# A change to a kernel

A Trainium2 kernel in raw Bass. Each change is traced through the code before it is run; then its result is given, and at the end why.

## The inputs

From the reference program:

~~~python
kernel_name = 'mk_gps_d2_gnn_r16_2b2e33'
~~~

The reference program's inputs, by name, type and shape:

~~~text
x: float32 [3125, 256]
src: int32 [100000]
dst: int32 [100000]
edge_attr_64: float32 [100000, 64]
L0_gnn_Wq: float32 [256, 256]
L0_gnn_Wk: float32 [256, 256]
L0_gnn_Wv: float32 [256, 256]
L0_gnn_W1: float32 [64, 256]
L0_gnn_b1: float32 [256]
L0_gnn_W2: float32 [256, 8]
L0_gnn_b2: float32 [8]
L0_gnn_Wo: float32 [256, 256]
L0_gnn_bo: float32 [256]
L0_mix_w_qkv: float32 [256, 768]
L0_mix_b_qkv: float32 [768]
L0_mix_kln_g: float32 [32]
L0_mix_kln_b: float32 [32]
L0_mix_vln_g: float32 [32]
L0_mix_vln_b: float32 [32]
L0_mix_w1: float32 [256, 256]
L0_mix_b1: float32 [256]
L0_mix_w2: float32 [256, 256]
L0_mix_b2: float32 [256]
L0_ffn_gate_w: float32 [256, 8]
L0_ffn_gate_b: float32 [8]
L0_ffn_w1: float32 [8, 256, 1024]
L0_ffn_b1: float32 [8, 1024]
L0_ffn_w2: float32 [8, 1024, 256]
L0_ffn_b2: float32 [8, 256]
L1_gnn_W1: float32 [256, 256]
L1_gnn_W2: float32 [256, 256]
L1_gnn_b: float32 [256]
L1_mix_Wqkv: float32 [768, 256]
L1_mix_ln1_g: float32 [256]
L1_mix_ln1_b: float32 [256]
L1_mix_W1: float32 [256, 256]
L1_mix_b1: float32 [256]
L1_mix_W2: float32 [256, 256]
L1_mix_b2: float32 [256]
L1_mix_ln2_g: float32 [256]
L1_mix_ln2_b: float32 [256]
L1_ffn_attention_mask: float32 [8, 1, 1, 256]
L1_ffn_wr: float32 [256, 1]
L1_ffn_br: float32 [1]
L1_ffn_w1: float32 [256, 1024]
L1_ffn_b1: float32 [1024]
L1_ffn_w2: float32 [1024, 256]
L1_ffn_b2: float32 [256]
~~~

## The kernel

This version passes the check below. Parts that the changes do not touch are left out, as marked.

~~~python
from contextlib import ExitStack
import concourse.bass as bass
from concourse import mybir
F32 = mybir.dt.float32
BF16 = mybir.dt.bfloat16
F32R = mybir.dt.float32r
I32 = mybir.dt.int32
U16 = mybir.dt.uint16
ALU = mybir.AluOpType
ACT = mybir.ActivationFunctionType
AX_X = mybir.AxisListType.X
N, E, D, H, FE = 3125, 100000, 256, 8, 64
HD = D // H
P = 128
RT = 125
# ... lines 16 to 27 left out
KC = D // P
RW = D + H
PP, PK = 98, 8
# ... lines 31 to 49 left out
EXPERTS, FF = 8, 1024
CAP = -(-5 * N // (4 * EXPERTS))
CAPR = 500
FC = FF // P
# ... lines 54 to 58 left out
class Kept:
    def __init__(self, kept):
        self.kept = kept
def stage(nc, s):
    ctx = ExitStack()
    def sb(name, shape, dt=F32):
        return ctx.enter_context(nc.sbuf_tensor(f"{s}_{name}", shape, dt))
    def ps(name, cols=512):
        return ctx.enter_context(nc.psum_tensor(f"{s}_{name}", [P, cols], F32))
    used = []
    def sem(name, kept=None):
        if kept is not None:
            return kept.enter_context(nc.semaphore(f"{s}_{name}"))
        used.append(ctx.enter_context(nc.semaphore(f"{s}_{name}")))
        return used[-1]
# ... lines 74 to 85 left out
def prepare(nc, K, I):
    ctx, sb, ps, sem = stage(nc, "prep")
    with ctx:
# ... lines 89 to 107 left out
        count = sb("count", [PP, PK])
# ... lines 109 to 152 left out
        cut = sem("cut")
        found_in = [sem(f"found_in{g}", kept=K.kept) for g in range(NG)]
# ... lines 155 to 158 left out
        def _(sp):
            sp.dma_start(dst_i[:], I["dst"].rearrange(e3, p=PP)).then_inc(dst_in, 16)
            for a, b in ((1, PP - 1), (PP - 1, PP)):
                sp.dma_start(prev_i[a:b, :], I["dst"][a * W - 1:b * W - 1].rearrange(e3, p=b - a)).then_inc(dst_in, 16)
            sp.dma_start(prev_i[0:1, 1:W], I["dst"][0:W - 1].rearrange(e3, p=1)).then_inc(dst_in, 16)
# ... lines 164 to 178 left out
            sp.dma_start(K.src_t[:, 0:ET], I["src"]).then_inc(src_in, 16)
# ... lines 180 to 187 left out
        def _(act):
            act.wait_ge(zeroed, 1)
            act.wait_ge(dst_in, 64)
            act.dma_start(K.qc_d.rearrange("(i p) d -> p i d", p=P),
                          zero[:].unsqueeze(1).to_broadcast([P, QR // P, 3 * D])).then_inc(zero_out, 16)
# ... lines 193 to 368 left out
def load_chunks(sp, dst, src, done):
    sp.dma_start(dst, src.rearrange("(c p) n -> p c n", p=P)).then_inc(done, 16)
def load_cols(sp, dst, src, done):
    for c in range(src.shape[0] // P):
        sp.dma_start(dst[:, c:c + 1], src[c * P:(c + 1) * P].rearrange("(p o) -> p o", o=1)).then_inc(done, 16)
def slot_tiles(i, u):
    return i - (u > 0)
class Norm:
    def __init__(self, K, sb, ps, sem):
        self.K = K
        self.eps = sb("ln_eps", [RT, 1])
        self.xn = [sb(f"ln_xn{u}", [RT, D]) for u in range(UN)]
        self.xt = [sb(f"ln_xt{u}", [P, KC, RT]) for u in range(UN)]
        self.stats = sb("ln_stats", [RT, NT, 6])
        self.mv = sb("ln_mv", [RT, NT, 2])
        self.dev = sb("ln_dev", [RT, NT])
        self.rdev = sb("ln_rdev", [RT, NT])
        self.psT = [ps(f"ln_psT{b}") for b in range(2)]
        self.eps_set = sem("ln_eps_set")
        self.step = sem("ln_step")
        self.dev_ready = sem("ln_dev_ready")
        self.xn_ready = sem("ln_xn_ready")
        self.turned = sem("ln_turned")
        self.xt_ready = sem("ln_xt_ready")
    def dve_deviations(self, dve):
        dve.memset(self.eps[:], EPS).then_inc(self.eps_set, 1)
        with dve.Fori(0, NG) as g:
            for u in range(UN):
                i = g * UN + u
                dve.bn_stats(self.stats[:, bass.ds(i, 1), :].rearrange("p o s -> p (o s)"),
                             self.K.x[:, bass.ds(i, 1), :].rearrange("p o d -> p (o d)")).then_inc(self.step, 1)
# ... lines 400 to 448 left out
def node_tables(nc, K, I):
    ctx, sb, ps, sem = stage(nc, "tab")
    with ctx:
# ... lines 452 to 482 left out
        w_in = sem("w_in")
# ... lines 484 to 496 left out
        q_out = [sem(f"q_out{u}", kept=K.kept) for u in range(UN)]
# ... lines 498 to 512 left out
        def _(sp):
# ... lines 514 to 530 left out
            def store(g, again):
                for u in range(UN):
                    i = g * UN + u
                    sp.wait_ge(kv_taken, i + 1)
                    sp.dma_start(K.kv_d[bass.ds(i * RT, RT), :], kvrow[RING[u]][:]).then_inc(kv_out[RING[u]], 16)
# ... lines 536 to 545 left out
        def _(pool):
# ... lines 547 to 559 left out
            pool.tensor_tensor(bres[:].rearrange("p (h d) -> p h d", d=HD), bias.rearrange("p (h d) -> p h d", d=HD),
                               bmean[:].unsqueeze(2).to_broadcast([1, 2 * H, HD]), ALU.subtract).then_inc(bias_cut, 1)
# ... lines 562 to 572 left out
            def affine(g, i, u, again):
# ... lines 574 to 576 left out
                for t in range(2):
                    pool.tensor_tensor(sca[:, t * H:(t + 1) * H, :], nrm[RING[u]][:, t * H:(t + 1) * H, :],
                                       gam[:, t:t + 1, :].to_broadcast([RT, H, HD]), ALU.mult).then_inc(sca_ready, 1)
# ... lines 580 to 582 left out
                for t in range(2):
                    pool.tensor_tensor(kvn[RING[u]][:, t * D:(t + 1) * D].rearrange("p (h d) -> p h d", h=H),
                                       sca[:, t * H:(t + 1) * H, :],
                                       bet[:, t:t + 1, :].to_broadcast([RT, H, HD]), ALU.add).then_inc(kvn_ready, 1)
# ... lines 587 to 594 left out
        def _(dve):
# ... lines 596 to 605 left out
            def invert(g, i, u, again):
# ... lines 607 to 611 left out
                dve.tensor_tensor(nrm[RING[u]][:], psM[RING[u]][0:RT, :].rearrange("p (h d) -> p h d", d=HD),
                                  hrdev[:].unsqueeze(2).to_broadcast([RT, 2 * H, HD]), ALU.mult).then_inc(nrm_ready, 1)
# ... lines 614 to 626 left out
            def lowest(g, i, u, again):
                if again:
                    dve.wait_ge(q_out[u], 16 * g)
                dve.tensor_copy(qidx[u][:], K.place[:, bass.ds(i, 1)]).then_inc(q_placed, 1)
# ... lines 631 to 722 left out
def edge_attention(nc, K, I):
    ctx, sb, ps, sem = stage(nc, "edge")
    with ctx:
        SW = 7 * H
        NW = 2
        w1 = sb("w1", [P, D])
# ... lines 729 to 731 left out
        b2 = sb("b2", [P, 1])
# ... lines 733 to 762 left out
        both = sb("both", [RT, D])
# ... lines 764 to 773 left out
        rows_in = [[sem(f"rows_in{p}{q}", kept=K.kept) for q in range(NQ)] for p in range(2)]
# ... lines 775 to 816 left out
        def _(sp):
            def load_windows(X, s):
# ... lines 819 to 821 left out
                for t in range(QT):
                    sp.dma_start(qw[:, s, t, :], K.qc_d[bass.ds(at[t], P), :], cond=at[1] < NARROW).then_inc(qw_in[s], 16)
# ... lines 824 to 833 left out
            for half in range(2):
                sp.dma_start(w1[half * FE:(half + 1) * FE, :], I["L0_gnn_W1"]).then_inc(w1_in, 16)
# ... lines 836 to 900 left out
        def _(pool):
# ... lines 902 to 904 left out
            def add_biases(it):
                if isinstance(it, int) and it == 0:
                    pool.wait_ge(obias_in, 32)
                    pool.tensor_tensor(both[:], obias[:, 0, :], obias[:, 1, :], ALU.add).then_inc(both_ready, 1)
                    pool.wait_ge(both_ready, 1)
                xi = K.x[:, bass.ds(it, 1), :].rearrange("p o d -> p (o d)")
                pool.tensor_tensor(xi, xi, both[:], ALU.add).then_inc(biased, 1)
# ... lines 912 to 930 left out
        def _(dve):
            def indices(G, p):
                dve.tensor_copy(idx[p][:], K.src_t[:, bass.ds(G * GT, GT)]).then_inc(idx_ready, 1)
            def slot_marks(X, s, g):
# ... lines 935 to 937 left out
                dve.tensor_tensor(slots[s % 2][:], sgb[h][:, (s % 2) * QT * EW:(s % 2 + 1) * QT * EW],
                                  K.rowb[:].to_broadcast([P, QT * EW]), ALU.is_equal).then_inc(slots_ready, 1)
# ... lines 940 to 961 left out
            def less_max(G):
                dve.wait_ge(gmx_ready, G + 1)
                dve.tensor_tensor(st[:], st[:], gmx[:], ALU.subtract).then_inc(dif_ready, 1)
                dve.tensor_copy(K.mfirst[:, bass.ds(G, 1)], gmx[:, 0:1]).then_inc(max_kept, 1)
                dve.tensor_copy(K.mlast[:, bass.ds(G, 1)], fmx[:, EW - 1:EW]).then_inc(max_kept, 1)
            def mix_values(it):
                dve.wait_ge(mix_mm, 4 * it + 2)
                dve.tensor_tensor(mr[:], ps_m[:, 0:KC * RT].rearrange("p (c n) -> p c n", c=KC),
                                  K.xt[:, :, bass.ds(it * RT, RT)], ALU.add).then_inc(mix_dve, 1)
# ... lines 971 to 992 left out
            def turn(it):
                for p in group_parts(it):
                    G = 2 * it + p
                    more = there(G + 1, EG)
                    for q in range(NQ):
# ... lines 998 to 1008 left out
                        dve.tensor_tensor(vals[q % 2][:, :, 0:D].rearrange("e t (h d) -> e t h d", h=H),
                                          kv[p][:, q * QT:(q + 1) * QT, D:2 * D].rearrange("e t (h d) -> e t h d", h=H),
                                          exg[:, q * QT * H:(q + 1) * QT * H].rearrange("e (t h) -> e t h", t=QT)
                                          .unsqueeze(3).to_broadcast([EW, QT, H, HD]), ALU.mult).then_inc(vals_ready, 1)
# ... lines 1013 to 1033 left out
        def _(act):
            act.wait_ge(w1_in, W1_IN)
            def hidden(G, half, k):
# ... lines 1037 to 1039 left out
                act.activation(hid[:, c, :, par, :], ps_h[n % 2][:].rearrange("p (b e) -> p b e", b=4),
                               ACT.Relu, bias=b1[:, c:c + 1]).then_inc(hid_ready, 1)
            def scores(G):
                act.wait_ge(st_done, G + 1)
                wait(act, ex_ready, G)
                act.activation(st[:], ps_s[:, 0:EW], ACT.Identity, bias=b2[:]).then_inc(st_ready, 1)
# ... lines 1046 to 1121 left out
        def _(pe):
            pe.wait_ge(w1_in, W1_IN)
            def hidden(G, half, k):
# ... lines 1125 to 1129 left out
                pe.matmul(ps_h[n % 2][:], w1[par * FE:(par + 1) * FE, c * P:(c + 1) * P],
# ... lines 1131 to 1162 left out
            def mix_query(it):
# ... lines 1164 to 1166 left out
                for co in range(KC):
                    for c in range(KC):
                        m = pe.matmul(ps_m[:, co * RT:(co + 1) * RT], mwq[:, c, co * P:(co + 1) * P],
                                      K.xt[:, c, bass.ds(it * RT, RT)], start=c == 0, stop=c == KC - 1)
# ... lines 1171 to 1248 left out
def join_attention(nc, K, I):
    ctx, sb, ps, sem = stage(nc, "join")
    with ctx:
# ... lines 1252 to 1288 left out
        kept = sem("kept")
# ... lines 1290 to 1300 left out
        bidx_in = sem("bidx_in", kept=K.kept)
        base_in = sem("base_in", kept=K.kept)
# ... lines 1303 to 1308 left out
        base_out = sem("base_out", kept=K.kept)
        row_in = [sem(f"row_in{g}", kept=K.kept) for g in range(NG)]
# ... lines 1311 to 1316 left out
        block = ctx.enter_context(nc.Block())
        @block.sync
        def _(sp):
            sp.dma_start(K.mfirst_d, K.mfirst[:]).then_inc(kept, 16)
            sp.dma_start(K.mlast_d, K.mlast[:]).then_inc(kept, 16)
# ... lines 1322 to 1325 left out
            sp.wait_ge(kept, 32)
            for dst, src in ((first, K.mfirst_d), (last, K.mlast_d)):
                sp.dma_start(dst[:].rearrange("h (t g) -> h t g", t=GT), src.rearrange("(t h) g -> h t g", h=H)).then_inc(t_in, 16)
# ... lines 1329 to 1358 left out
        def _(dve):
# ... lines 1360 to 1416 left out
            for k in range(EK):
                dve.tensor_tensor(rhs[:, k, 0:D].rearrange("p (h d) -> p h d", h=H),
                                  edge0[:, k, 0:D].rearrange("p (h d) -> p h d", h=H),
                                  K.join[:, k, 0:H].unsqueeze(2).to_broadcast([EP, H, HD]), ALU.mult).then_inc(rhs_ready, 1)
# ... lines 1421 to 1425 left out
            for k in range(EK):
                dve.wait_ge(joined, k + 1)
                J = psS[k % 3][0:EP, :]
                dve.tensor_tensor(base[:, k, 0:D].rearrange("p (h d) -> p h d", h=H),
                                  base[:, k, 0:D].rearrange("p (h d) -> p h d", h=H),
                                  J[:, RW:JW].unsqueeze(2).to_broadcast([EP, H, HD]), ALU.mult).then_inc(scaled, 1)
# ... lines 1432 to 1434 left out
            def mean(i):
# ... lines 1436 to 1444 left out
                dve.scalar_tensor_tensor(out=outn[b][:].rearrange("p (h d) -> p h d", h=H),
                                         in0=row[:, i, 0:D].rearrange("p (h d) -> p h d", h=H), scalar=K.has[:, i:i + 1],
                                         in1=rden[b][:].unsqueeze(2).to_broadcast([RT, H, HD]),
# ... lines 1448 to 1471 left out
        def _(pe):
# ... lines 1473 to 1498 left out
                    pe.wait_ge(x_ready, i - 1)
                for c in range(KC):
                    m = pe.matmul(psO[i % 2][0:RT, 0:D], outt[i % 2][:, c, :], wo[:, c, :], start=c == 0, stop=c == KC - 1)
                m.then_inc(out_done, 1)
            pe.wait_ge(wo_in, 16)
            for i in range(NT + 1):
                if i < NT:
# ... lines 1506 to 1512 stand in the diff
        gb = sb("gb", [RT, EXPERTS])
        zero = sb("zero", [RT, 4, D])
        xall = sb("xall", [RT, NT, D])
        eps = sb("eps", [RT, 1])
        stats = sb("stats", [RT, NT, 6])
        mv = sb("mv", [RT, NT, 2])
        dev = sb("dev", [RT, NT])
        rdev = sb("rdev", [RT, NT])
        xt = [sb(f"xt{u}", [P, KC, RT]) for u in range(UN)]
        TE = [RT, NT, EXPERTS]
        logit = sb("logit", TE)
        power = sb("power", TE)
        GE = [RT, UN, EXPERTS]
# ... lines 1526 to 1529 left out
        EG_ = [RT, EXPERTS, UN]
# ... lines 1531 to 1535 left out
        base = sb("base", [RT, EXPERTS])
# ... lines 1537 to 1540 left out
        kept = sb("kept", [RT, NT])
# ... lines 1542 to 1548 left out
        w_in = sem("w_in")
# ... lines 1550 to 1566 left out
        placed = sem("placed", kept=K.kept)
        block = ctx.enter_context(nc.Block())
        flat = "p e i -> p (e i)"
        W = EXPERTS * UN
        @block.sync
        def _(sp):
            load_chunks(sp, gw[:], I["L0_ffn_gate_w"], w_in)
            sp.dma_start(gb[:], bcast_row(I["L0_ffn_gate_b"], RT)).then_inc(w_in, 16)
# ... lines 1575 to 1580 stand in the diff
            pool.iota(eid_i[:], [[0, UN], [1, EXPERTS]], base=-EXPERTS, channel_multiplier=0).then_inc(consts, 1)
            pool.memset(keep[:], 1.0).then_inc(consts, 1)
            pool.memset(base[:], 0.0).then_inc(consts, 1)
            pool.wait_ge(consts, 4)
            pool.memset(keep[:, :, 0:1], 0.0).then_inc(consts, 1)
            pool.wait_ge(zeroed, 16 * EXPERTS)
            for g in range(NG):
                pool.wait_ge(routed, g + 1)
                pool.nop(nofuse=True)
                for i in range(g * UN, (g + 1) * UN):
                    pool.indirect_dma_start(K.ebuf_d, bass.IndirectOffsetOnAxis(ap=place[:, i:i + 1], axis=0), xall[:, i, :], None,
                                            bounds_check=EXPERTS * CAPR - 1, oob_is_err=False).then_inc(placed, 16)
            pool.wait_ge(placed, 16 * NT)
        @block.vector
        def _(dve):
# ... lines 1596 to 1617 left out
            def keep_logits(g):
                for i in range(g * UN, (g + 1) * UN):
                    dve.wait_ge(l_done, i + 1)
                    dve.tensor_tensor(logit[:, i, :], psL[i % 2][0:RT, 0:EXPERTS], gb[:], ALU.add).then_inc(l_ready, 1)
            def route(g):
# ... lines 1623 to 1626 left out
                then(dve.tensor_tensor(lg, lg, big[:, own].unsqueeze(2).to_broadcast(GE), ALU.subtract))
# ... lines 1628 to 1630 left out
                dve.tensor_tensor(hote[:].rearrange("p e i -> p i e"), eid[:], best[:, own].unsqueeze(2).to_broadcast(GE),
                                  ALU.is_equal).then_inc(chosen, 1)
                also(dve.tensor_scalar(expert[:, own], best[:, own], float(EXPERTS), float(CAPR), ALU.add, ALU.mult))
# ... lines 1634 to 1638 left out
                then(dve.tensor_tensor(run[:], run[:], base[:].unsqueeze(2).to_broadcast(EG_), ALU.add))
# ... lines 1640 to 1645 left out
                also(dve.tensor_scalar(kept[:, own], pos[:, own], float(CAP), None, ALU.is_lt))
# ... lines 1647 to 1649 left out
                then(dve.scalar_tensor_tensor(out=slot[:, own], in0=kept[:, own], scalar=-float(EXPERTS * CAPR), in1=slot[:, own],
                                              op0=ALU.mult, op1=ALU.add))
                dve.tensor_scalar(place[:, own], slot[:, own], float(EXPERTS * CAPR), None, ALU.add).then_inc(routed, 1)
# ... lines 1653 to 1670 left out
            then(dve.tensor_tensor(K.prob[:], K.prob[:], kept[:], ALU.mult))
# ... lines 1672 to 1692 left out
        def _(pe):
# ... lines 1694 to 1701 left out
            def logits(i):
# ... lines 1703 to 1705 left out
                for c in range(KC):
                    m = pe.matmul(psL[i % 2][0:RT, 0:EXPERTS], xt[i % UN][:, c, :], gw[:, c, :], start=c == 0, stop=c == KC - 1)
                m.then_inc(l_done, 1)
            def count(g):
# ... lines 1710 to 1714 left out
            for i in range(NT):
# ... lines 1716 to 1718 left out
                if i % UN == 1 and i > UN:
                    count(i // UN - 1)
            count(NG - 1)
class Items:
    def __init__(self, K, I, sb, sem):
        self.K, self.I = K, I
        W = PK * EW
        self.ri = sb("it_ri", [PP, W], I32)
        self.sg = sb("it_sg", [PP, W], BF16)
        self.ends = sb("it_ends", [P, ET])
        self.pick = sb("it_pick", [PP, PK, PW], BF16)
        self.src = sb("it_src", [PP, W])
        self.u = sb("it_u", [P, IB, EW])
        self.hi = sb("it_hi", [PP, W])
        self.number = sb("it_number", [P, IB])
        self.down = sb("it_down", [P, IB])
        self.tile = sb("it_tile", [P, IB])
        self.tile_i = sb("it_tile_i", [P, IB], I32)
        self.junk = sb("it_junk", [P, ET], BF16)
        self.off = sb("it_off", [P, IB])
        self.row_v = sb("it_row_v", [P, IB])
        self.bad = sb("it_bad", [P, IB, EW])
        self.loaded = sem("it_loaded")
        self.step = sem("it_step")
        self.counted = sem("it_counted")
        self.picked = sem("it_picked")
        self.kept = sem("it_kept", kept=K.kept)
        self.rows_in = sem("it_rows_in", kept=K.kept)
        self.coded = sem("it_coded")
    def sp_loads(self, sp):
        K, e3 = self.K, "(p k) -> p k"
# ... lines 1750 to 1753 left out
    def dve_rows(self, dve):
        K = self.K
# ... lines 1756 to 1766 left out
        hi, src = self.hi[:], self.src[:]
        then(dve.tensor_copy(src, self.ri[:]))
        then(dve.tensor_scalar(hi, src, -float(RT // 2), 1.0 / RT, ALU.add, ALU.mult))
# ... lines 1770 to 1773 left out
        also(dve.scalar_tensor_tensor(out=self.pick[:, :, 2 * EW:PW], in0=hi.rearrange(k3, j=EW), scalar=-float(RT),
                                      in1=src.rearrange(k3, j=EW), op0=ALU.mult, op1=ALU.add))
# ... lines 1776 to 1792 left out
    def pool_codes(self, pool):
        K = self.K
        pool.wait_ge(self.step, 8)
        pool.dma_start(K.pick_d.rearrange("(p k) w -> p k w", p=PP), self.pick[:]).then_inc(self.kept, 16)
# ... lines 1797 to 1801 left out
        pool.wait_ge(self.kept, 16)
# ... lines 1803 to 1809 left out
        pool.tensor_tensor(self.u[:], K.pk[:, :, 0:EW], self.off[:].unsqueeze(2).to_broadcast([P, IB, EW]),
                           ALU.add).then_inc(self.coded, 1)
        pool.wait_ge(self.coded, 2)
        pool.tensor_tensor(self.bad[:], self.u[:], self.u[:], ALU.mult).then_inc(self.coded, 1)
        pool.wait_ge(self.coded, 3)
        pool.tensor_scalar(self.bad[:], self.bad[:], 1.5, FAR, ALU.is_gt, ALU.mult).then_inc(self.coded, 1)
        pool.tensor_tensor(self.u[:], self.u[:], K.pk[:, :, EW:2 * EW], ALU.add).then_inc(self.coded, 1)
# ... lines 1817 to 1822 stand in the diff
        self.K = K
        self.lo = [sb(f"deg_lo{b}", [EW, self.CT, RT], BF16) for b in range(2)]
        self.hi = [sb(f"deg_hi{b}", [EW, self.CT, self.HW], BF16) for b in range(2)]
        self.part = sb("deg_part", [P, RT])
        self.pick = sb("deg_pick", [P, NT])
        self.folded = sem("deg_folded")
        self.parted = sem("deg_parted")
        self.ps = ps("deg_ps")
        self.marked = sem("deg_marked")
        self.counted = sem("deg_counted")
    def dve_marks(self, dve, e, k, p, static):
        c = e * self.CH + k
        b = (p * self.CH + k) % 2
        tiles = bass.ds(c * self.CT, self.CT)
        if not static or c >= 2:
            dve.wait_ge(self.counted, c - 1)
        for marks, digit, n in ((self.lo, self.K.src_lo, RT), (self.hi, self.K.src_hi, self.HW)):
            dve.tensor_tensor(marks[b][:], self.K.colb[:, 0:n].unsqueeze(1).to_broadcast([EW, self.CT, n]),
                              digit[:, tiles].unsqueeze(2).to_broadcast([EW, self.CT, n]), ALU.is_equal
                              ).then_inc(self.marked, 1)
    def pe_count(self, pe, e, k, p, static):
# ... lines 1844 to 1846 left out
        for j in range(self.CT):
            q = j % 4
            m = pe.matmul(self.ps[self.HW * q:self.HW * (q + 1), 0:RT], self.hi[b][:, j, :], self.lo[b][:, j, :],
                          start=static and c == 0 and j < 4,
                          stop=static and c == EXPERTS * self.CH - 1 and j >= self.CT - 4, skip_group_check=True)
        m.then_inc(self.counted, 1)
    def dve_keep(self, dve):
# ... lines 1854 to 1859 left out
        dve.wait_ge(self.counted, EXPERTS * self.CH)
# ... lines 1861 to 1867 left out
class Final:
    def __init__(self, K, tiles, rt, out, sb, sem):
        self.K, self.tiles, self.rt, self.out = K, tiles, rt, out
        self.row = K.xrow[0:rt, 0:tiles, :]
        self.own = K.xt[0:rt].rearrange("p c n -> p (c n)")[:, 0:tiles * (D + 2)].rearrange("p (t d) -> p t d", d=D + 2)
        self.node = sb("end_node", [rt, tiles], I32)
        self.kept = sem("end_kept")
        self.sorted = sem("end_sorted", kept=K.kept)
        self.own_in = sem("end_own_in")
        self.node_ready = sem("end_node_ready")
        self.row_ready = sem("end_row_ready")
        self.row_out = sem("end_row_out", kept=K.kept)
    def sp_rows(self, sp):
        for g in range(NG):
            sp.dma_start(self.out[g * UN * RT:(g + 1) * UN * RT, :].rearrange("(t p) d -> p t d", p=RT),
                         self.K.xw[:, g * UN:(g + 1) * UN, 0:D]).then_inc(self.kept, 16)
        sp.wait_ge(self.sorted, 16 * NT)
        sp.dma_start(self.own, self.K.sel_d.rearrange("(t p) d -> p t d", p=self.rt)).then_inc(self.own_in, 16)
    def pool_rows(self, pool):
# ... lines 1887 to 1890 left out
        pool.wait_ge(self.kept, 16 * NG)
# ... lines 1892 to 1898 left out
    def dve_row(self, dve, Y, y, bias, y_ready):
        dve.tensor_tensor(self.row[:, Y, :], y, bias[:, 0:D], ALU.add).then_inc(y_ready, 1)
        first = self.tiles - 2 * UT
        if Y < first:
            return
        if Y == first:
            dve.wait_ge(self.own_in, 16)
            dve.tensor_copy(self.node[:], self.own[:, :, D + 1]).then_inc(self.node_ready, 1)
        n = Y - first
        for Z in range(3 * n, 3 * n + 3) if n < UT else (Y,):
# ... lines 1909 to 1915 stand in the diff
    shared = not callable(weights)
# ... lines 1917 to 1927 stand in the diff
        y = [sb(f"y{b}", [rt, D]) for b in range(2)]
        b1u = sb("b1u", [P, FC])
# ... lines 1930 to 1937 stand in the diff
        rows_in = [sem(f"rows_in{b}") for b in range(2)]
        turned = sem("turned")
        rowt_ready = sem("rowt_ready")
        hid_done = sem("hid_done")
        hid_ready = sem("hid_ready")
        y_done = sem("y_done")
        y_ready = sem("y_ready")
        y_out = [sem(f"y_out{b}") for b in range(2)]
        end = Final(K, units * MT, rt, dst, sb, sem) if final else None
        degrees = Degrees(K, sb, ps, sem) if count else None
        items = Items(K, I, sb, sem) if count else None
        block = ctx.enter_context(nc.Block())
        def w_slot(p):
            return 0 if shared else p
        def pairs(eng, turn):
            last = units // 2 - 1
            turn(0, False, True)
            if last > 1:
                with eng.Fori(1, last) as it:
                    turn(it, True, True)
            turn(last, True, False)
        @block.sync
        def _(sp):
# ... lines 1961 to 1975 stand in the diff
            if final:
                end.sp_rows(sp)
            def turn(it, more):
                for p in range(2):
                    e = it * 2 + p
                    if more:
                        sp.wait_ge(turned, KC * (e + 1))
                        load_rows(e + 2, p)
                    for t in range(0 if final else MT):
                        Y = e * MT + t
                        sp.wait_ge(y_ready, Y + 1)
                        sp.dma_start(dst[bass.ds(Y * rt, rt), :], y[t % 2][:]).then_inc(y_out[t % 2], 16)
                    if more and not shared:
                        load_weights(e + 2, p)
            with sp.Fori(0, units // 2 - 1) as it:
                turn(it, True)
            turn(units // 2 - 1, False)
            for b in range(0 if final else 2):
                sp.wait_ge(y_out[b], 16 * units * MT // 2)
        @block.gpsimd
        def _(pool):
            if count:
                items.pool_codes(pool)
            if final:
                end.pool_rows(pool)
        @block.tensor
        def _(pe):
            pe.wait_ge(b_in, 32)
            pe.transpose(psT[0][:, 0:nb * FC], b1r[:], K.ident[0:nb * FC, 0:nb * FC]).then_inc(b1_turned, 1)
            pe.wait_ge(b1_ready, 1)
            def turn_rows(e, p, it, first):
                pe.wait_ge(rows_in[p], 16 * (it + 1))
                for c in range(KC):
                    if not first:
                        pe.wait_ge(rowt_ready, KC * (e - 1) + c + 1)
                    for t in range(MT):
                        m = pe.transpose(psT[c][:, t * rt:(t + 1) * rt], rows[p][:, t, c * P:(c + 1) * P], K.ident[0:rt, 0:rt])
                    m.then_inc(turned, 1)
            def turn(it, again, more):
                if not again:
                    turn_rows(0, 0, 0, True)
                for p in range(2):
                    e = it * 2 + p
                    pe.wait_ge(w_in[w_slot(p)], 32 if shared else 32 * (it + 1))
                    pe.wait_ge(rowt_ready, KC * (e + 1))
                    for f in range(FC):
                        if again or p or f >= 2:
                            pe.wait_ge(hid_ready, FC * e + f - 1)
                        for c in range(KC):
                            m = pe.matmul(psH[f % 2][:, 0:UR], w1[w_slot(p)][:, c, f * P:(f + 1) * P], rowt[p][:, c, :],
                                          start=c == 0, stop=c == KC - 1)
                        m.then_inc(hid_done, 1)
                        if count and f in (2, 4, 5, 7):
# ... lines 2029 to 2031 left out
                    pe.wait_ge(hid_ready, FC * (e + 1))
                    for t in range(MT):
                        if again or p or t >= 2:
                            pe.wait_ge(y_ready, MT * e + t - 1)
                        for f in range(FC):
                            m = pe.matmul(psY[t % 2][0:rt, 0:D], hid[:, f, t * rt:(t + 1) * rt], w2[w_slot(p)][:, f, :],
                                          start=f == 0, stop=f == FC - 1)
                        m.then_inc(y_done, 1)
                        if count and t:
                            degrees.pe_count(pe, e, 3 + t, p, isinstance(e, int))
            pairs(pe, turn)
            if count:
                degrees.pe_fold(pe)
        @block.scalar
        def _(act):
            def turn(it, again, more):
                for p in range(2):
                    e = it * 2 + p
                    act.wait_ge(bu_ready, e + 1)
                    for f in range(FC):
                        act.wait_ge(hid_done, FC * e + f + 1)
# ... lines 2053 to 2055 left out
        def _(dve):
            dve.wait_ge(b1_turned, 1)
            dve.tensor_copy(b1[:], psT[0][:, 0:nb * FC]).then_inc(b1_ready, 1)
            dve.wait_ge(b1_ready, 1)
            def keep_turned(e, p, again):
                for c in range(KC):
                    dve.wait_ge(turned, KC * e + c + 1)
                    if again:
                        dve.wait_ge(hid_done, FC * (e - 1))
                    dve.tensor_copy(rowt[p][:, c, :], psT[c][:, 0:UR]).then_inc(rowt_ready, 1)
            def turn(it, again, more):
                if not again:
                    keep_turned(0, 0, False)
                for p in range(2):
                    e = it * 2 + p
                    if again or p:
                        dve.wait_ge(hid_ready, FC * e)
                        dve.wait_ge(y_done, MT * e)
                    eb = 0 if shared else e
                    dve.tensor_copy(b1u[:], b1[:, bass.ds(eb * FC, FC)]).then_inc(bu_ready, 1)
                    if count:
# ... lines 2077 to 2085 left out
                    for t in range(MT):
                        Y = e * MT + t
                        if count and t < 3:
                            degrees.dve_marks(dve, e, 4 + t, p, isinstance(e, int))
                        dve.wait_ge(y_done, Y + 1)
                        if final:
                            end.dve_row(dve, Y, psY[t % 2][0:rt, 0:D], b2, y_ready)
# ... lines 2093 to 2095 left out
                        dve.tensor_tensor(y[t % 2][:], psY[t % 2][0:rt, 0:D], b2[:, bass.ds(eb * D, D)], ALU.add
                                          ).then_inc(y_ready, 1)
                    if count and not again:
                        items.dve_tiles(dve, 2 * p, 3)
            pairs(dve, turn)
            if count:
                degrees.dve_keep(dve)
def message_tables(nc, K, I):
    ctx, sb, ps, sem = stage(nc, "mtab")
    with ctx:
# ... lines 2106 to 2129 left out
        w_in = sem("w_in")
        row_in = [sem(f"row_in{u}", kept=K.kept) for u in range(UN)]
# ... lines 2132 to 2160 left out
        block = ctx.enter_context(nc.Block())
# ... lines 2162 to 2173 left out
        def _(pool):
            def gather(i):
# ... lines 2176 to 2178 left out
                pool.indirect_dma_start(row[i % UN][:], None, K.ey_d, bass.IndirectOffsetOnAxis(ap=K.slot[:, i:i + 1], axis=0)
# ... lines 2180 to 2199 left out
            for s in range(STEPS):
                for part, lag in ((second, NORM + 1), (third, NORM + 2)):
                    if tile_of(s, lag) is not None:
                        part(s - lag)
                i = tile_of(s, CLEAN - UN + 1)
                if i is not None and i >= UN:
                    gather(i)
        @block.vector
        def _(dve):
# ... lines 2209 to 2254 left out
            for s in range(STEPS):
                n = tile_of(s, NORM)
                if n is not None and n % UN == 0:
                    inverse(n // UN)
                for part, lag in ((normalise, NORM), (finite, CLEAN), (values, VALUES), (limit, CLEAN), (aggregate, MOMENTS), (merge, CLEAN),
                                  (keys, KEYS), (add, CLEAN), (measure, CLEAN)):
                    if tile_of(s, lag) is not None:
# ... lines 2262 to 2272 left out
        def _(act):
# ... lines 2274 to 2308 left out
            for s in range(STEPS):
                n = tile_of(s, NORM)
                if n is not None and n % UN == 0:
                    deviation(n // UN)
                for part, lag in ((scale, CLEAN), (keep_turned, NORM), (first, NORM), (values, VALUES), (second, NORM + 2),
                                  (exponential, VALUES)):
                    if tile_of(s, lag) is not None:
                        part(s - lag)
        @block.tensor
        def _(pe):
# ... lines 2319 to 2349 left out
            for s in range(STEPS + 1):
                for part, lag in ((accumulate, SUM), (turn, NORM), (key_value, KV)):
                    if tile_of(s, lag) is not None:
                        part(s - lag)
def edge_messages(nc, K, I):
    ctx, sb, ps, sem = stage(nc, "msg")
    with ctx:
# ... lines 2357 to 2365 left out
        b2 = sb("b2", [RT, D])
# ... lines 2367 to 2387 left out
        w_in = sem("w_in")
# ... lines 2389 to 2440 left out
        def _(sp):
# ... lines 2442 to 2444 left out
            sp.dma_start(b2[:], bcast_row(I["L1_mix_b2"], RT)).then_inc(w_in, 16)
            def turn(it):
                for gl in range(GL):
                    g = it * GL + gl
                    sp.wait_ge(row_ready, g + 1)
                    sp.dma_start(K.part1_d[bass.ds(g * GR, GR), :], rows[gl % 3][:].bitcast(I32)).then_inc(rows_out[gl % 3], 16)
# ... lines 2451 to 2454 left out
        def _(pe):
# ... lines 2456 to 2464 left out
            def count(g, gl, b):
# ... lines 2466 to 2538 left out
        def _(pool):
            pool.wait_ge(w_in, W_IN)
            def add_bias(it, what, j, later):
                T = it * UN + j - later
                if what == "hidden":
                    pool.wait_ge(x1_turned, T + 1)
                    pool.tensor_tensor(x1[held(j - later)][:], x1[held(j - later)][:], b2[:], ALU.add).then_inc(residual, 1)
# ... lines 2546 to 2608 left out
        def _(dve):
            dve.memset(eps[:], EPS).then_inc(w_in, 1)
            dve.tensor_copy(twice[:], K.colb[:, 0:RT].unsqueeze(2).to_broadcast([EW, RT, 2])).then_inc(twice_ready, 1)
# ... lines 2612 to 2618 left out
            def marks(g, j):
# ... lines 2620 to 2622 left out
                for out, width, digit in ((lom[j], RT, lo_t), (com[j], IC, code_t)):
                    dve.tensor_tensor(out[:], twice[:, 0:width, :].unsqueeze(1).to_broadcast([EW, n2, width, 2]),
                                      digit[:, bass.ds(g * GI + i0, 2 * n2)].rearrange("e (k j) -> e k j", j=2).unsqueeze(2)
                                      .to_broadcast([EW, n2, width, 2]), ALU.is_equal).then_inc(marked, 1)
# ... lines 2627 to 2629 left out
            def mix(it, what, j, later):
# ... lines 2631 to 2671 left out
                if what == "norm2":
# ... lines 2673 to 2678 left out
                    xo = K.x[:, bass.ds(T, 1), :].rearrange("p o d -> p (o d)")
# ... lines 2680 to 2695 left out
def join_messages(nc, K, I):
    ctx, sb, ps, sem = stage(nc, "mjoin")
    with ctx:
        w1 = sb("w1", [P, KC, D])
        w2 = sb("w2", [P, KC, D])
# ... lines 2701 to 2722 left out
        w_in = sem("w_in")
# ... lines 2724 to 2728 left out
        edge_in = sem("edge_in", kept=K.kept)
        base_in = sem("base_in", kept=K.kept)
        joined = sem("joined")
        base_ready = sem("base_ready")
        base_out = sem("base_out", kept=K.kept)
        row_in = [sem(f"row_in{g}", kept=K.kept) for g in range(NG)]
# ... lines 2735 to 2745 left out
        block = ctx.enter_context(nc.Block())
        @block.sync
        def _(sp):
            sp.dma_start(drow[:], bcast_row(K.dfirst_d, EP)).then_inc(drow_in, 16)
            load_chunks(sp, w1[:], I["L1_gnn_W1"], w_in)
            load_chunks(sp, w2[:], I["L1_gnn_W2"], w_in)
# ... lines 2752 to 2860 left out
        def _(pe):
# ... lines 2862 to 2881 left out
            def products(i):
# ... lines 2883 to 2886 left out
                for k, w in enumerate((w1, w2)):
# ... lines 2888 to 2897 left out
def route_topk(nc, K, I):
    ctx, sb, ps, sem = stage(nc, "topk")
    with ctx:
# ... lines 2901 to 2939 left out
        w_in = sem("w_in")
# ... lines 2941 to 2955 left out
        placed = sem("placed", kept=K.kept)
        block = ctx.enter_context(nc.Block())
# ... lines 2958 to 2986 left out
        def _(dve):
# ... lines 2988 to 3000 left out
            def weigh(g):
# ... lines 3002 to 3004 left out
                dve.tensor_tensor(prod[g % 2][:], xall[:, g * UN:(g + 1) * UN, :], wr[:].unsqueeze(1).to_broadcast([RT, UN, D]),
# ... lines 3006 to 3034 left out
            then(dve.tensor_tensor(flip[:], flip[:], under[:].unsqueeze(2).to_broadcast([RT, NT, 2]), ALU.mult))
            then(dve.tensor_tensor(key[:], half[:], flip[:], ALU.add))
            rounds = 0
            for w, value in enumerate((key[:, :, 1], low[:])):
                for size in DIGITS:
                    then(dve.tensor_scalar(thr[:], K.col[0:RT, 1:LV + 1], float(size), base[w][:, 0:1], ALU.mult, ALU.add))
                    dve.tensor_tensor(over[:], value.unsqueeze(1).to_broadcast([RT, LV, NT]),
                                      thr[:].unsqueeze(2).to_broadcast([RT, LV, NT]), ALU.is_ge).then_inc(tallied, 1)
# ... lines 3043 to 3076 left out
        @block.tensor
        def _(pe):
            pe.wait_ge(consts, 3)
            for r in range(2 * len(DIGITS)):
                pe.wait_ge(tallied, r + 1)
                pe.matmul(psC[0:RT, 0:LV * NT], onesb[:], over[:].rearrange("p l i -> p (l i)"), start=True, stop=True).then_inc(counted, 1)
            pe.wait_ge(picked, 2)
            flat = sel[:].rearrange("p w i -> p (w i)")
# ... lines 3085 to 3095 stand in the diff
        def sb(name, shape, dt=F32):
            return ctx.enter_context(nc.sbuf_tensor(f"all_{name}", shape, dt))
        def dram(name, shape, dt=F32):
            return nc.dram_tensor(f"scratch_{name}", shape, dt).ap()
        K = Kept(ctx)
        K.x = sb("x", [RT, NT, D])
        K.ident = sb("ident", [P, P])
        K.tri = sb("tri", [P, P])
        K.ones = sb("ones", [P, P])
        K.col = sb("col", [P, P])
        K.colb = sb("colb", [P, P], BF16)
        K.row_i = sb("row_i", [P, 1], I32)
        K.rowf = sb("rowf", [P, 1])
        K.rowb = sb("rowb", [P, 1], BF16)
        K.identb = sb("identb", [P, P], BF16)
        K.deg = sb("deg", [RT, NT])
        K.mfirst = sb("mfirst", [P, EG])
        K.mlast = sb("mlast", [P, EG])
        K.part_d = dram("part", [ET * P, RW], I32)
        K.has = sb("has", [RT, NT])
        K.rdeg = sb("rdeg", [RT, NT])
        K.join = sb("join", [EP, EK, 2 * H + 1])
        K.tilebase = sb("tilebase", [P, NT])
        K.prob = sb("prob", [RT, NT])
        K.slot = sb("slot", [RT, NT], I32)
        K.ebuf_d = dram("ebuf", [EXPERTS * CAPR, D])
        K.ey_d = dram("ey", [EXPERTS * CAPR, D])
        K.part1_d = dram("part1", [UN * GL * GR, D], I32)
        K.pick_d = dram("pick", [ET, PW], BF16)
        K.v_d = dram("v", [ET])
        K.ends_d = dram("ends", [ET])
        K.row0_d = dram("row0", [ET])
        K.startp = sb("startp", [RT, NT, 2], I32)
        K.far = sb("far", [1, 2], I32)
        K.bidx = sb("bidx", [EP, EK, 2], I32)
        K.start_d = dram("start", [N + 1, 2], I32)
        K.tbuf_d = dram("tbuf", [UT * TU * TKR, D])
        K.sel_d = dram("sel", [UT * TU * TKR, D + 2])
        K.mks = sb("mks", [P, KC, H])
        K.weight = sb("weight", [RT, NT])
        K.mfirst_d = dram("mfirst", [P, EG])
        K.mlast_d = dram("mlast", [P, EG])
        K.src_hi, K.src_lo = (sb(n, [EW, ET], BF16) for n in ("shi", "slo"))
        K.dfirst = sb("dfirst", [EP, EK])
        K.xt = sb("xt", [P, KC, N])
        K.mkv = sb("mkv", [P, KC, P])
        K.kv_d = dram("kv", [N + 1, 2 * D])
        K.qc_d = dram("qc", [QR, 3 * D], BF16)
        K.tile_d = dram("tile", [ET, TW])
        K.seg_d = dram("seg", [ET * EW], BF16)
        K.neg_d = dram("neg", [ET, EW + 1])
        K.cont_d = dram("cont", [ET])
        K.dfirst_d = dram("dfirst", [ET])
        K.code_d = dram("code", [ET])
        K.single_d = dram("single", [ET])
        with ExitStack() as first_layer:
            def sb0(name, shape, dt=F32):
                return first_layer.enter_context(nc.sbuf_tensor(f"first_{name}", shape, dt))
# ... lines 3154 to 3161 left out
        K.pk = sb("pk", [P, IB, PW], BF16)
        K.row0 = sb("row0", [EP, EK])
        K.e0 = sb("e0", [EP, EK], I32)
        layer0_experts(nc, K, I)
        K.wqkv_t = sb("wqkv_t", [P, KC, 3 * D])
        K.w1_t = sb("w1_t", [P, KC, D])
        K.w2_t = sb("w2_t", [P, KC, D])
        K.xrow = sb("xrow", [RT, NT, D])
        K.fp = sb("fp", [RT, NT, 3, D], BF16)
# ... lines 3171 to 3173 left out
        K.xw = K.fp[:].rearrange("p i t d -> p i (t d)").bitcast(F32)[:, :, 0:D + 2]
        route_topk(nc, K, I)
        networks(nc, K, I, "ffn1", TU, TKR, (I["L1_ffn_w1"], I["L1_ffn_w2"]),
                 I["L1_ffn_b1"].rearrange("(c p) -> c p", p=P), I["L1_ffn_b2"].rearrange("(o d) -> o d", o=1),
                 ACT.Gelu_apprx_tanh, K.tbuf_d, out, final=True)
_OUT = ((N, D), "float32")
_INS = ["x", "src", "src_row", "dst", "edge_t", "L0_gnn_Wq", "L0_gnn_Wk", "L0_gnn_Wv", "L0_gnn_W1", "L0_gnn_b1", "L0_gnn_W2",
        "L0_gnn_b2", "L0_gnn_Wo", "L0_gnn_bo", "L0_mix_w_qkv", "L0_mix_b_qkv", "L0_mix_kln_g", "L0_mix_kln_b",
        "L0_mix_vln_g", "L0_mix_vln_b", "L0_mix_w1", "L0_mix_b1", "L0_mix_w2", "L0_mix_b2", "L0_ffn_gate_w",
        "L0_ffn_gate_b", "L0_ffn_w1", "L0_ffn_b1", "L0_ffn_w2", "L0_ffn_b2", "L1_gnn_W1", "L1_gnn_W2", "L1_gnn_b",
        "L1_mix_Wqkv_t", "L1_mix_ln1_g", "L1_mix_ln1_b", "L1_mix_W1_t", "L1_mix_b1", "L1_mix_W2_t", "L1_mix_b2",
        "L1_mix_ln2_g", "L1_mix_ln2_b", "L1_ffn_wr", "L1_ffn_br", "L1_ffn_w1", "L1_ffn_b1", "L1_ffn_w2", "L1_ffn_b2"]
def kernel(**inputs):
# ... lines 3187 to 3192 left out
    src = _np.append(_np.asarray(inputs["src"]), _np.full(pad, N, _np.int32)).astype(_np.int32)
    dst = _np.append(_np.asarray(inputs["dst"]), _np.full(pad, N, _np.int32)).astype(_np.int32)
    edge = _np.append(_np.asarray(inputs["edge_attr_64"]), _np.zeros((pad, FE), _np.float32), axis=0)
    edge = edge.reshape(EG, 4, 2, 2, EW, FE).transpose(0, 3, 5, 2, 1, 4).reshape(EG, P, 8 * EW)
    inputs = {**inputs, "src": src.reshape(ET, EW).T, "src_row": src, "dst": dst, "edge_t": edge,
              **{f"{n}_t": _np.asarray(inputs[n]).T for n in ("L1_mix_Wqkv", "L1_mix_W1", "L1_mix_W2")}}
    arrays, args = {}, {}
    for name in _INS:
        a = _np.ascontiguousarray(inputs[name])
        arrays[f"in_{name}_dram"] = a
        args[name] = nc.dram_tensor(f"in_{name}_dram", a.shape, _mybir.dt.from_np(a.dtype), kind="ExternalInput").ap()
    shape, dtype = _OUT
    out = nc.dram_tensor("out_0_dram", shape, _mybir.dt.from_np(_np.dtype(dtype)), kind="ExternalOutput").ap()
# ... lines 3206 to 3208 left out
~~~

## The check

Each version is built for the chip and then run in the instruction-level simulator with its race detector on. The run must end, and the outputs must be finite and agree with the reference within bounds. A version can fail by a data race, a semaphore race, a deadlock, NaN or inf, wrong values, a read of memory that it has not written, or a refusal by the build. The simulator fills memory that was never written with NaN and refuses most reads of bytes that still belong to an earlier tile.

## Change 1, to the kernel above

~~~diff
--- before.py
+++ after.py
@@ -1506,7 +1506,7 @@
                     turn(i)
                 if i >= 1:
                     product(i - 1)
-def route_experts(nc, K, I):
+def route_experts(nc, K, I, A, weights, bias1, bias2):
     ctx, sb, ps, sem = stage(nc, "route")
     with ctx:
         gw = sb("gw", [P, KC, EXPERTS])
@@ -1575,6 +1575,9 @@
             sp.wait_ge(consts, 1)
             for e in range(EXPERTS):
                 sp.dma_start(K.ebuf_d[e * CAPR:(e + 1) * CAPR, :].rearrange("(t p) d -> p t d", p=RT), zero[:]).then_inc(zeroed, 16)
+            A.sp_biases(sp, bias1, bias2)
+            for e in range(2):
+                A.sp_weights(sp, e, weights(e))
         @block.gpsimd
         def _(pool):
             pool.memset(zero[:], 0.0).then_inc(consts, 1)
@@ -1817,6 +1820,21 @@
         pool.wait_ge(self.coded, 5)
         pool.tensor_tensor(K.pk[:, :, 0:EW], self.u[:], self.bad[:], ALU.add).then_inc(self.coded, 1)
         pool.wait_ge(self.coded, 6)
+class Ahead:
+    def __init__(self, K, s, sb, sem, nw, nb, rt):
+        self.w1 = [sb(f"{s}_w1{b}", [P, KC, FF]) for b in range(nw)]
+        self.w2 = [sb(f"{s}_w2{b}", [P, FC, D]) for b in range(nw)]
+        self.b1r = sb(f"{s}_b1r", [nb * FC, P])
+        self.b2 = sb(f"{s}_b2", [rt, nb * D])
+        self.w_in = [sem(f"w_in{b}") for b in range(nw)]
+        self.b_in = sem("b_in")
+    def sp_weights(self, sp, b, pair):
+        m1, m2 = pair
+        sp.dma_start(self.w1[b][:], m1.rearrange("(c p) f -> p c f", p=P)).then_inc(self.w_in[b], 16)
+        sp.dma_start(self.w2[b][:], m2.rearrange("(c p) d -> p c d", p=P)).then_inc(self.w_in[b], 16)
+    def sp_biases(self, sp, bias1, bias2):
+        sp.dma_start(self.b1r[:], bias1).then_inc(self.b_in, 16)
+        sp.dma_start(self.b2[:], bias2.to_broadcast(list(self.b2[:].shape))).then_inc(self.b_in, 16)
 class Degrees:
     CH, CT, HW = 7, 14, 32
     def __init__(self, K, sb, ps, sem):
@@ -1909,7 +1927,7 @@
             dve.wait_ge(y_ready, Z + 1)
             dve.scalar_tensor_tensor(out=self.row[:, Z, :], in0=self.row[:, Z, :], scalar=self.own[:, Z, D:D + 1],
                                      in1=self.own[:, Z, 0:D], op0=ALU.mult, op1=ALU.add).then_inc(self.row_ready, 1)
-def networks(nc, K, I, s, units, rt, weights, bias1, bias2, func, src, dst, count=False, final=False):
+def networks(nc, K, I, s, units, rt, weights, bias1, bias2, func, src, dst, count=False, final=False, ahead=None):
     ctx, sb, ps, sem = stage(nc, s)
     MT = UT
     UR = MT * rt
@@ -1917,11 +1935,9 @@
     nb = 1 if shared else units
     with ctx:
         nw = 1 if shared else 2
-        w1 = [sb(f"w1{b}", [P, KC, FF]) for b in range(nw)]
-        w2 = [sb(f"w2{b}", [P, FC, D]) for b in range(nw)]
-        b1r = sb("b1r", [nb * FC, P])
+        A = ahead if ahead is not None else Ahead(K, s, sb, sem, nw, nb, rt)
+        w1, w2, b1r, b2, w_in, b_in = A.w1, A.w2, A.b1r, A.b2, A.w_in, A.b_in
         b1 = sb("b1", [P, nb * FC])
-        b2 = sb("b2", [rt, nb * D])
         rows = [sb(f"rows{b}", [rt, MT, D]) for b in range(2)]
         rowt = [sb(f"rowt{b}", [P, KC, UR]) for b in range(2)]
         hid = sb("hid", [P, FC, UR])
@@ -1930,8 +1946,6 @@
         psT = [ps(f"psT{b}") for b in range(KC)]
         psH = [ps(f"psH{b}") for b in range(2)]
         psY = [ps(f"psY{b}") for b in range(2)]
-        w_in = [sem(f"w_in{b}") for b in range(nw)]
-        b_in = sem("b_in")
         b1_turned = sem("b1_turned")
         b1_ready = sem("b1_ready")
         bu_ready = sem("bu_ready")
@@ -1961,15 +1975,14 @@
             def load_rows(e, p):
                 sp.dma_start(rows[p][:], src[bass.ds(e * UR, UR), :].rearrange("(t p) d -> p t d", p=rt)).then_inc(rows_in[p], 16)
             def load_weights(e, p):
-                m1, m2 = weights if shared else weights(e)
-                sp.dma_start(w1[p][:], m1.rearrange("(c p) f -> p c f", p=P)).then_inc(w_in[p], 16)
-                sp.dma_start(w2[p][:], m2.rearrange("(c p) d -> p c d", p=P)).then_inc(w_in[p], 16)
-            sp.dma_start(b1r[:], bias1).then_inc(b_in, 16)
-            sp.dma_start(b2[:], bias2.to_broadcast([rt, nb * D])).then_inc(b_in, 16)
+                A.sp_weights(sp, p, weights if shared else weights(e))
+            if ahead is None:
+                A.sp_biases(sp, bias1, bias2)
             load_rows(0, 0)
-            load_weights(0, 0)
+            if ahead is None:
+                load_weights(0, 0)
             load_rows(1, 1)
-            if not shared:
+            if ahead is None and not shared:
                 load_weights(1, 1)
             if count:
                 items.sp_loads(sp)
@@ -3085,11 +3098,13 @@
             pe.matmul(psB[0:RT, 0:2 * NT], K.ones[0:RT, 0:RT], flat, start=True, stop=True).then_inc(ranked, 1)
             pe.matmul(psA[0:RT, 0:2 * NT], K.tri[0:RT, 0:RT], flat, start=True, stop=True).then_inc(ranked, 1)
 def layer0_experts(nc, K, I):
-    route_experts(nc, K, I)
-    networks(nc, K, I, "ffn0", EXPERTS, RT,
-             lambda e: tuple(I[w][bass.ds(e, 1)].rearrange("o a b -> (o a) b") for w in ("L0_ffn_w1", "L0_ffn_w2")),
-             I["L0_ffn_b1"].rearrange("e (c p) -> (e c) p", p=P), I["L0_ffn_b2"].rearrange("(o e) d -> o (e d)", o=1),
-             ACT.Relu, K.ebuf_d, K.ey_d, count=True)
+    weights = lambda e: tuple(I[w][bass.ds(e, 1)].rearrange("o a b -> (o a) b") for w in ("L0_ffn_w1", "L0_ffn_w2"))
+    bias1, bias2 = I["L0_ffn_b1"].rearrange("e (c p) -> (e c) p", p=P), I["L0_ffn_b2"].rearrange("(o e) d -> o (e d)", o=1)
+    with ExitStack() as both:
+        A = Ahead(K, "net0", lambda n, shape, dt=F32: both.enter_context(nc.sbuf_tensor(n, shape, dt)),
+                  lambda n: K.kept.enter_context(nc.semaphore(f"net0_{n}")), 2, EXPERTS, RT)
+        route_experts(nc, K, I, A, weights, bias1, bias2)
+        networks(nc, K, I, "ffn0", EXPERTS, RT, weights, bias1, bias2, ACT.Relu, K.ebuf_d, K.ey_d, count=True, ahead=A)
 def program(nc, I, out):
     ctx = ExitStack()
     with ctx:
~~~

### Trace

1. Hunks in order.
 - `route_experts` gains `A, weights, bias1, bias2`.
 - Its sync block issues `A.sp_biases` and two `A.sp_weights` after the zero stores: SBUF w1, w2, b1r, b2; semaphores w_in[0..1], b_in.
 - New class `Ahead` owns those six names and the load helpers.
 - `networks` gains `ahead=None` and takes the six names from `A`.
 - The allocations of `b2`, `w_in` and `b_in` in `networks` go.
 - The sync block of `networks` skips bias and first weight loads when `ahead` is given.
 - `layer0_experts` builds one `Ahead` in an outer `ExitStack` and passes it to both stages.

2. Are names and shapes the same for layer 0? `Ahead(K, "net0", ..., 2, EXPERTS, RT)` gives nw = 2, nb = 8, rt = 125. In `networks`, weights is a lambda, so `shared` is False, nb = units = 8, nw = 2. w1 is [128, 2, 1024], w2 [128, 8, 256], b1r [64, 128], b2 [125, 2048], each equal to the removed line. The tensors become net0_w10, net0_w11, net0_w20, net0_w21, net0_b1r, net0_b2, all distinct. The supplied lambda takes `(n, shape, dt=F32)` and `Ahead` calls it with two arguments. The semaphore lambda takes one name and gets one. `K.kept` is the context stored by `Kept(ctx)`.

3. Layer 1 passes no `ahead`. `weights` is a tuple, so nw = 1 and nb = 1. `Ahead(K, s, sb, sem, 1, 1, rt)` uses the stage's own `sb` and `sem`, and the doubled prefix "ffn1_ffn1_w10" is only a name. The sync order is `A.sp_biases`, `load_rows(0, 0)`, `load_weights(0, 0)` with the pair, `load_rows(1, 1)`, and no second weight load because it is shared. That is the earlier order exactly: w_in[0] reaches 32, and the tensor engine waits for 32.

4. The broadcast in `sp_biases`: `bias2.to_broadcast(list(self.b2[:].shape))`. For layer 0 the source is [1, 2048] and the list is [125, 2048]; for layer 1, [1, 256] and [rt, 256]. Both equal the old `[rt, nb * D]`. An access pattern's shape is already read in `load_cols` as `src.shape[0]`. The source is DRAM and repeats, which a DMA source may do; the destination names each element once.

5. Semaphore counts for layer 0, by hand. In route, b_in gets 16 + 16 = 32. For e = 0, w_in[0] gets 32; for e = 1, w_in[1] gets 32. In `networks` at it = 0 the tensor engine waits `32 * (it + 1)` = 32 on each slot. `turn(0, True)` then calls `load_weights(2, 0)` and `load_weights(3, 1)`: 64 on each. Middle, it = 1: the wait is 64, met by experts 2 and 3; loads 4 and 5 follow. The Fori runs it = 0, 1, 2, so the last loads are 6 and 7, giving 128. At it = 3 the wait is 32 * 4 = 128. No count is short, so there is no hang here.

6. Could the two DMAs of one pair make an early wait pass? Two DMAs share w_in[b], but the waits are for the full sum outstanding. The next pair on that slot is issued only after every `sp.wait_ge(y_ready, Y + 1)` of the expert in the slot, that is after matmuls which themselves followed the wait. The value 32 is therefore reached only when both first loads landed, which agrees with the Trainium skill's DMA page, where only the full increment means that all data has landed.

7. Does the removal of the first weight loads leave a reader unguarded? Readers of w1 and w2 are the matmuls after `pe.wait_ge(w_in[w_slot(p)], ...)`. The reader of b1r is the transpose after `pe.wait_ge(b_in, 32)`. The vector engine reads b2 only after `y_done`, and begins with `dve.wait_ge(b1_turned, 1)`, which follows b_in = 32. Each read is ordered by a semaphore increment of the DMA itself, not by the stage boundary, so the DMA being in flight when route's block ends does no harm to these.

8. Could the semaphores be cleared between stages while the loads are in flight? `sem(name, kept)` puts a semaphore in `used` only when `kept` is None. What is done with `used` stands in left-out lines. The layer 0 semaphores come from `K.kept.enter_context(nc.semaphore(...))`, so they are in no stage's `used` list and are not freed when route's `ctx` closes. A cleanup over `used` cannot touch 32 already counted or on its way.

9. Do the target bytes stay allocated? The tensors enter `both`, which opens before `route_experts` and closes after `networks`. Route's tensors are allocated above them and freed between; the network tensors take that space. No route or network tensor can share bytes with w1, w2, b1r or b2 while the DMAs run. After `both` closes, all eight experts' matmuls are in `networks`, and its sync block waits for y_out, which follows every use.

10. First write into those bytes: earlier stages used them. The stores into w1 now come from route's sync block, behind `sp.wait_ge(consts, 1)` and the zero stores. Is an older user still active? Route's own tensors lay in this region before and were written early by the same stage (`pool.memset(zero[:], 0.0)`, `load_chunks(sp, gw[:], ...)`), so the boundary before route had to hold for them too. The boundary code itself is left out; nothing printed shows a DMA of an earlier stage left running on SBUF.

11. Space. `Ahead` holds 2 × 8192 + 2 × 8192 + 512 + 8192 = 41,472 bytes a partition. Route's printed tensors are xall 25,600, zero 4,096, five xt of 1000 in total about 5,000 and small tables. `networks` with the same 41,472 holds rows, rowt, hid (16,000 bytes at UR = 500), `Items` and `Degrees`, which is more than route's printed set. The network stage's peak is unchanged. The whole total cannot be formed, but route's new sum stays below the network sum that already fits, as far as printed.

12. Semaphores: layer 0 holds the same three during `networks`; they now persist for the rest of the program. The total is limited by the 256 on the core (the skill's overview), of which some are reserved. The printed kept sets are groups of five or fewer and singles, dozens in all, so three more look affordable; the total is not printed.

13. Engine order on sync in route: the zero stores are issued before the new DMAs, and the pool's `wait_ge(zeroed, 16 * EXPERTS)` needs only them. The new DMAs carry no wait, so no cycle appears. The scatter writes `K.ebuf_d`, disjoint from weights and biases. `weights(e)` with a Python 0 or 1 uses `bass.ds(e, 1)` as the old `load_weights(0, 0)` did.

14. Weighing: counts, shapes, lifetimes and readers all close. The riskiest new access is the weight DMA still in flight across the end of route; `pe.wait_ge(w_in[w_slot(p)], ...)` closes it, on a semaphore outside both stages' `used` lists. What remains is the unseen stage boundary and unprinted totals of space and semaphores. The forecast is a pass.

Verdict before the run: it passes the check (chance of passing: 88 in 100).

### Result

The version passed the check. It also gave the right result on a Trainium2 chip.

## Why change 1 passed

A near version deadlocked:

~~~text
DeadlockException: Deadlock detected!
simulate(): machine quiescent with 30 timeline(s) still parked — deadlock:
  core 0 I-22692: parked on SemWait { wait: SyncWait { sync_type: semaphore, id: 157, ant_name: Some("ffn1_turned"), wait_mode: sem_ge_imm, wait_value: Some(2), wait_reg: None }, receive_overhead_ns: 0 }
  core 0 I-22777: parked on SemWait { wait: SyncWait { sync_type: semaphore, id: 106, ant_name: Some("ffn1_end_node_ready"), wait_mode: sem_ge_imm, wait_value: Some(1), wait_reg: None }, receive_overhead_ns: 8 }
[cut]
~~~

From that version to this one:

~~~diff
--- before.py
+++ after.py
@@ -1979,10 +1979,8 @@
             if ahead is None:
                 A.sp_biases(sp, bias1, bias2)
-            if not final:
-                load_rows(0, 0)
+            load_rows(0, 0)
             if ahead is None:
                 load_weights(0, 0)
-            if not final:
-                load_rows(1, 1)
+            load_rows(1, 1)
             if ahead is None and not shared:
                 load_weights(1, 1)
~~~

The near version broke the first two row loads in `networks`. The change puts `if ahead is None` around bias and weight loads only; `load_rows(0, 0)` and `load_rows(1, 1)` stay unconditional. `Ahead` loads weights and biases, never rows, so nobody else fills `rows` for the first two units in either layer.

The near version put `if not final:` on both calls. For "ffn1", `rows_in[0]` stays 0 while the tensor engine needs `pe.wait_ge(rows_in[p], 16 * (it + 1))`, 16 at the first trip. No row transpose runs, so `turned` stays 0. The sync engine waits at `sp.wait_ge(turned, KC * (e + 1))`, which is 2 for e = 0, before `load_rows(e + 2, p)`: the message's `ffn1_turned` at 2. The parked `ffn1_end_node_ready` at 1 is likely the Pool wait, in left-out lines; `dve_row` increments it only after `y_done`. The tensor engine's own wait is not in the printed part of the message.

The moved weight loads hold because `w_in` and `b_in` come from `K.kept`, the tensors sit in `both`, and each slot count is 32 before the first read. The rule, that a wait needs an issued increment, comes from the code.

The trace in hindsight. The forecast was right. Steps 5 to 9 decided it: `w_in` counts of 32, 64 and 128 match the waits, and tensors and semaphores outlive both stages. 

The trace never counted `rows_in`; step 3 only lists the two row loads for layer 1, which is the place the near version broke. Step 11's "five xt" uses a `UN` whose definition is left out; step 12's "groups of five or fewer" likewise rests on sizes not printed; step 10 infers that the stage boundary holds, though its code is left out, and step 8 leaves open what is done with `used`, as it says. The pass settles the doubts about space, semaphore total and boundary for this build; the chip run also gave the right result.

To carry over. When first loads are moved ahead into an earlier stage behind a flag, list every first load in the block and check that each one skipped has another issuer, and that each one not moved is still issued, for every caller that waits for it.
